# A change to a kernel

A Trainium2 kernel in raw Bass. Each change is traced through the code before it is run; then its result is given, and at the end why.

## The inputs

From the reference program:

~~~python
kernel_name = 'mk_cond_seq_d2_seqx_r8_58cd03'
~~~

The reference program's inputs, by name, type and shape:

~~~text
x: float32 [2, 512, 128]
cond_1024: float32 [2, 128]
L0_cond_ln1_g: float32 [128]
L0_cond_ln1_b: float32 [128]
L0_cond_ln2_g: float32 [128]
L0_cond_ln2_b: float32 [128]
L0_cond_ada_w: float32 [128, 768]
L0_cond_ada_b: float32 [768]
L0_cond_grid_wq: float32 [128, 128]
L0_cond_grid_wk: float32 [128, 128]
L0_cond_grid_wv: float32 [128, 128]
L0_cond_grid_wo: float32 [128, 128]
L0_cond_reg_wq: float32 [128, 128]
L0_cond_reg_wk: float32 [128, 128]
L0_cond_reg_wv: float32 [128, 128]
L0_cond_reg_wo: float32 [128, 128]
L0_cond_ent_wq: float32 [128, 128]
L0_cond_ent_wk: float32 [128, 128]
L0_cond_ent_wv: float32 [128, 128]
L0_cond_ent_wo: float32 [128, 128]
L0_cond_sem_wq: float32 [128, 128]
L0_cond_sem_wk: float32 [128, 128]
L0_cond_sem_wv: float32 [128, 128]
L0_cond_sem_wo: float32 [128, 128]
L0_cond_fus_wg: float32 [512, 4]
L0_cond_fus_bg: float32 [4]
L0_cond_fus_wo: float32 [128, 128]
L0_cond_ffn_w1: float32 [128, 512]
L0_cond_ffn_w2: float32 [512, 128]
L0_cond_ffn_w3: float32 [128, 512]
L1_cond_norm_g: float32 [128]
L1_cond_norm_b: float32 [128]
L1_cond_Wq: float32 [128, 128]
L1_cond_bq: float32 [128]
L1_cond_Wk: float32 [128, 128]
L1_cond_bk: float32 [128]
L1_cond_Wv: float32 [128, 128]
L1_cond_bv: float32 [128]
L1_cond_emb_W: float32 [128, 256]
L1_cond_emb_b: float32 [256]
L1_cond_sn_g: float32 [128]
L1_cond_sn_b: float32 [128]
L1_cond_out_W: float32 [128, 128]
L1_cond_out_b: float32 [128]
~~~

## The kernel

This version passes the check below. Parts that the changes do not touch are left out, as marked.

~~~python
from contextlib import ExitStack
import concourse.bass as bass
from concourse import mybir
F32 = mybir.dt.float32
BF16 = mybir.dt.bfloat16
ALU = mybir.AluOpType
ACT = mybir.ActivationFunctionType
AX = mybir.AxisListType
P = 128
B, S, D = 2, 512, 128
T = B * S
NT = T // P
QT = S // P
H, DH = 16, 8
G = 4
NG = H // G
F = 512
FT = F // P
# ... lines 19 to 21 left out
HALF = P // 2
# ... lines 23 to 28 left out
OUTS = 16 * 2 * 3
LOADS = 16 * 2 * 2
STEPS = 2 * B * NG
VW = 32
# ... lines 33 to 40 stand in the diff
AV_AT = (0, 2, 1, 1)
LOC_SOFT = 4
WO_AT, FOLD_AT, MT_AT = 4, 6, 11
TOKENS = 2 * NT + NT // 2
C_GAIN, C_BIAS, C_NG, C_NB, C_BK, C_COND, C_ADA, C_END = 0, 3, 6, 7, 8, 9, 11, 17
A_W, A_ID, A_GW, A_HM, A_LM, A_END = (C_END + n for n in (0, 768, 896, 1152, 1280, 1304))
R_G, R_BQ, R_BV, R_OB, R_COND, R_FB, R_END = 0, 256, 384, 512, 640, 896, 900
W_WO, W_FWO, W_FWG, W_W1, W_W3, W_W2, W_QV, W_K, W_OUT, W_END = (
    0, 512, 640, 656, 1168, 1680, 2192, 2448, 2576, 2704)
def program(nc, x, pk_a, pk_b, pk_c, rows, cst_bf, stk_c, out):
    ctx = ExitStack()
    with ctx:
# ... lines 53 to 56 left out
        qk_dram = [[nc.dram_tensor(f"qk_{t}{s}", [B * NG, G, DH, TERMS, S], BF16).ap() for s in "kq"] for t in "gs"]
        x_sb = sb("x_sb", [P, NT, D])
# ... lines 59 to 61 left out
        rw = sb("rw", [P, R_END])
# ... lines 63 to 68 left out
        prod = sb("prod", [P, 5 * NT * D])
        parts_mem = sb("parts", [P, 4, 3, B, S], BF16)
        kv = sb("kv", [P, 5, 2, NT, D])
        ql = sb("ql", [P, 2, NT, D])
# ... lines 73 to 86 left out
        ga = sb("ga", [P, 3, B])
# ... lines 88 to 91 left out
        wop = sb("wop", [P, B, 4, D + 4])
# ... lines 93 to 102 left out
        woT_sb = oev[:, :].rearrange("p (i c) -> p i c", i=4)
        ident = pa[:, A_ID:A_ID + P]
# ... lines 105 to 120 left out
        oT_sb = kvf[:, 0:2048].rearrange("p (n i c) -> p n i c", n=QT, i=4)
        xh = kvf[:, 2048:3072].rearrange("p (t d) -> p t d", t=NT)
        nT = kvf[:, 3072:4096].rearrange("p (b s) -> p b s", b=B)
# ... lines 124 to 129 left out
        u_sb = a_buf[:, 0:2].rearrange("p n g s -> p (n g s)").rearrange("p (f b s) -> p f b s", f=FT, b=B)
        kt_sb = prod[:, 0:1024].rearrange("p (t d) -> p t d", t=NT)
        qT_sb = prod[:, 1024:2048].rearrange("p (b s) -> p b s", b=B)
        hT = prod[:, 2048:3072].rearrange("p (b s) -> p b s", b=B)
        t4 = prod[:, 3072:4096].rearrange("p (b s) -> p b s", b=B)
        xgb = prod[:, 4096:5120].rearrange("p (t d) -> p t d", t=NT)
        w2g = wb[:, 0:B * F].rearrange("p (b f d) -> p b f d", b=B, f=FT)
# ... lines 137 to 152 stand in the diff
            return ps[:, i, :]
# ... lines 154 to 160 stand in the diff
            return 2 * min(j, NT) + max(j - NT, 0)
        names = """warm_in warmed x0_in x1_in pa_in pg_in wqk_in wb_in wo_in wc_in rg_in rw_in cb_in cst_in grid0_out sem0_out
          grid1_out sem1_out kv_moved out_done dve_chain act_chain gp_chain tanh_c siluT silb_ready ada_mm gr_mm ga_ready gr_ready var1 rstd1 xh1_ready xT1
# ... lines 164 to 170 stand in the diff
        sm = {n: sem(n) for n in names}
        load_done = [sem(f"load_done{u}") for u in range(4)]
        v_done = [sem(f"v_done{u}") for u in range(4)]
        m_done = [[sem(f"m_done{u}_{p}") for p in range(2)] for u in range(4)]
        def chainer(eng, s):
            count = [0]
            def link(ins):
                count[0] += 1
                ins.then_inc(s, 1)
                eng.wait_ge(s, count[0])
            return link
# ... lines 182 to 184 left out
        def _(sp):
            xs = x.rearrange("b (t p) d -> b p t d", p=P)
            sp.dma_start(x_sb[:, 0:QT, :], xs[0]).then_inc(sm["x0_in"], 16)
            sp.dma_start(pa[:, 0:A_GW], pk_a[:, 0:A_GW]).then_inc(sm["pa_in"], 16)
            sp.dma_start(wb[:, 0:512], pk_b[:, 0:512]).then_inc(sm["wqk_in"], 16)
            sp.dma_start(x_sb[:, QT:NT, :], xs[1]).then_inc(sm["x1_in"], 16)
# ... lines 191 to 193 left out
            sp.dma_start(rw[:, R_G:R_BQ], rows[:, R_G:R_BQ]).then_inc(sm["rg_in"], 16)
# ... lines 195 to 197 left out
            def parts_out(i):
# ... lines 199 to 202 left out
                for k, (j0, c, first) in enumerate(runs):
                    sp.wait_ge(sm[f"part{k + 1}"], i + 1)
                    src = parts_mem[:, n, first:first + (c if side else 1), b, :]
                    sp.dma_start(dst[:, j0:j0 + c, :], src if side else src.broadcast_to([P, c, S])) \
                        .then_inc(qk_out[ty][b], 16)
            def load(u, bg):
                for side in range(2):
                    src = qk_dram[u % 2][side].rearrange("n (p s) d j q -> n s (d j) p q", s=2)
# ... lines 211 to 213 left out
            def max_rows(step):
                u = step % 4
                sp.wait_ge(sm["mt_evac"], step + 1)
                for h in HEADS:
                    at = HALF * (h % 2) + MROW
                    sp.dma_start(stk[at:at + PARTS, u, 1, h // 2, :],
                                 mrow[PARTS * h:PARTS * (h + 1), u % 2, :]).then_inc(m_done[u][h // 2], 16)
            def neighbours():
                sp.wait_ge(sm["tok_act"], 3 * NT)
                for slot, to, at, edge, tile_to, tile_at in ((0, 1, 0, 0, 1, 0), (2, 0, 1, P - 1, 0, 1)):
                    far = P - 1 - edge
                    end = (NT - 1) * (edge > 0)
                    for dst, src in ((kv[to:to + BULK, slot], kv[at:at + BULK, 1]),
# ... lines 227 to 230 left out
                        sp.dma_start(dst, src).then_inc(sm["kv_moved"], 16)
# ... lines 232 to 239 left out
            sp.dma_start(rw[:, R_BQ:R_END], rows[:, R_BQ:R_END]).then_inc(sm["rw_in"], 16)
# ... lines 241 to 255 left out
            for pair in range(NT // 2):
                sp.wait_ge(sm["o_ready"], pair + 1)
                dst = out.rearrange("b (n t p) d -> p (b n) t d", n=2, p=P)
                sp.dma_start(dst[:, pair], x_sb[:, 2 * pair:2 * pair + 2, :]).then_inc(sm["out_done"], 16)
            sp.wait_ge(sm["out_done"], 16 * (NT // 2))
        @block.gpsimd
        def _(gp):
            link = chainer(gp, sm["gp_chain"])
# ... lines 264 to 271 left out
            gp.tensor_copy(silb[:, :, :], sil[:, 2, :].unsqueeze(2).broadcast_to([P, B, P])).then_inc(sm["silb_ready"], 1)
# ... lines 273 to 288 left out
            def split(step):
# ... lines 290 to 292 left out
                gp.wait_ge(sm["s_max"], 16 * (step + 1))
# ... lines 294 to 297 left out
                gp.tensor_tensor(r, m, mprt[:, par, :, :, 0], ALU.subtract).then_inc(sm["split_step"], 1)
# ... lines 299 to 301 left out
                gp.tensor_tensor(mprt[:, par, :, :, 2], r, mprt[:, par, :, :, 1], ALU.subtract).then_inc(sm["m_split"], 1)
# ... lines 303 to 321 left out
            def local_part(n):
# ... lines 323 to 335 left out
                elif n == LOC_SOFT:
                    gp.wait_ge(sm["loc_max"], 1)
                    gp.tensor_tensor(l5[:, 0:3, :], l5[:, 0:3, :], lsm[:, 0:1, :].broadcast_to([P, 3, NT * H]), ALU.subtract)
                    gp.tensor_tensor(l5[:, 3:5, :], l5[:, 3:5, :], lsm[:, 1:2, :].broadcast_to([P, 2, NT * H]),
                                     ALU.subtract).then_inc(sm["loc_soft"], 1)
                elif n == LOC_SOFT + 2:
                    gp.wait_ge(sm["loc_exp"], 1)
                    link(gp.tensor_tensor(lsm[:, :, :], l5[:, 0:4:3, :], l5[:, 1:5:3, :], ALU.add))
                    gp.tensor_tensor(lsm[:, 0, :], lsm[:, 0, :], l5[:, 2, :], ALU.add).then_inc(sm["loc_sum"], 1)
# ... lines 345 to 407 left out
        def max_evac(act, step, par):
            act.wait_ge(sm["mt_ready"], step + 1)
            act.activation(mrow[:, par, :], bank(7)[0:3 * G, 0:S // 2].bitcast(BF16), ACT.Copy).then_inc(sm["mt_evac"], 1)
        @block.scalar
        def _(act):
            link = chainer(act, sm["act_chain"])
            act.wait_ge(sm["pa_in"], 16)
            act.activation(sil[:, 0, :], pa[:, C_COND:C_COND + B], ACT.Tanh, scale=0.5).then_inc(sm["tanh_c"], 1)
# ... lines 416 to 422 left out
            for i in range(9):
# ... lines 424 to 428 left out
                if i >= 1:
                    b, n = (i - 1) // 4, (i - 1) % 4
                    act.wait_ge(sm["resid1"], i)
                    act.activation(parts_mem[:, n, 1, b, :], resid[(i - 1) % 4], ACT.Copy).then_inc(sm["part2"], 1)
                if i == 3:
                    nx1(1)
            def wo_evac():
                act.wait_ge(sm["woT"], 1)
                act.activation(woT_sb, bank(7).rearrange("p (i c) -> p i c", i=4), ACT.Copy).then_inc(sm["woT_sb"], 1)
            for t in range(NT):
                act.wait_ge(sm["tok_mm"], t + 1)
                bk = bank(token_bank(t))
                act.activation(ql[:, :, t, :], bk[:, 0:256].rearrange("p (a d) -> p a d", a=2), ACT.Copy, scale=SCALE) \
                    .then_inc(sm["tok_act"], 1)
                act.activation(vc[:, :, NG * (t // QT):NG * (t // QT + 1), t % QT, :],
                               bk[:, 256:512].rearrange("p (a g c) -> p a g c", a=2, g=NG), ACT.Copy) \
# ... lines 445 to 448 left out
            for j in range(NT, TOKENS):
                act.wait_ge(sm["tok_mm"], j + 1)
                src = bank(token_bank(j))
                if j < 2 * NT:
                    dst = kv[:, 1:4:2, :, j - NT, :]
                    act.activation(dst, src.rearrange("p (n a d) -> p n a d", n=2, a=2), ACT.Copy).then_inc(sm["tok_act"], 1)
                else:
                    t = 2 * (j - 2 * NT)
                    act.activation(kv[:, 4, :, t:t + 2, :], src.rearrange("p (t a d) -> p a t d", t=2, a=2), ACT.Copy) \
# ... lines 458 to 462 left out
            def o_evac(n):
                act.wait_ge(sm["a_free"], 4 * n + 2)
                act.wait_ge(sm["ot_ready"], n + 1)
                act.activation(oev[:, :], bank(6), ACT.Copy).then_inc(sm["o_evac"], 1)
            def step(n):
                for kt in range(QT):
                    if 4 * n + kt >= A_BUFS:
                        act.wait_ge(sm["a_free"], 4 * n + kt - A_BUFS + 3)
                    for pos, h in enumerate(HEADS):
                        act.wait_ge(sm["st_ready"], 16 * n + 4 * kt + pos + 1)
                        act.activation(a_buf[:, (4 * n + kt) % A_BUFS, h, :], bank(st_bank(n, kt, pos)), ACT.Exp) \
                            .then_inc(sm["st_free"], 1)
                        if kt == 1 and pos == 3:
                            o_evac(n)
                            if n + 1 < STEPS:
                                max_evac(act, n + 1, (n + 1) % 2)
# ... lines 479 to 489 stand in the diff
            for n in range(STEPS):
                step(n)
# ... lines 492 to 498 stand in the diff
                act.wait_ge(sm["h_mm"], 2 * n + 1)
                if n >= 2:
                    act.wait_ge(sm["h_v"], n - 1)
                act.activation(th[:, n % 2], bank(2 + 2 * (n % 2)), ACT.Tanh, scale=0.5).then_inc(sm["h_tanh"], 1)
            def nx3(b):
                act.wait_ge(sm["xT3"], b + 1)
                act.activation(nT[:, b, :], bank(LAST[b][0]), ACT.Identity, scale=pa[:, C_NG:C_NG + 1],
                               bias=pa[:, C_NB:C_NB + 1]).then_inc(sm["nx3"], 1)
            def k_exp(b):
                act.wait_ge(sm["k_max"], b + 1)
                act.activation(kx[:, b, :], bank(LAST[b][2]), ACT.Exp, bias=ksm[:, b, 2:3],
                               accum_out=ksm[:, b, 3:4]).then_inc(sm["k_exp"], 1)
            def v_copy(b):
                act.wait_ge(sm["qv_mm"], 2 * (b + 1))
                act.activation(v_sb[:, QT * b:QT * (b + 1), :], bank(LAST[b][1]).rearrange("p (t d) -> p t d", t=QT),
                               ACT.Copy).then_inc(sm["v_ready"], 1)
            def q_exp(b):
                act.wait_ge(sm["q_max"], b + 1)
                qb = q_sb[:, QT * b:QT * (b + 1), :]
                act.activation(qb, qb, ACT.Exp).then_inc(sm["q_exp"], 1)
            def k_copy(b):
                act.wait_ge(sm["kt_mm"], b + 1)
                act.activation(kt_sb[:, QT * b:QT * (b + 1), :], bank(LAST[b][2]).rearrange("p (t d) -> p t d", t=QT),
                               ACT.Copy).then_inc(sm["kt_sb"], 1)
            def q_copy(b):
                act.wait_ge(sm["qT"], b + 1)
                act.activation(qT_sb[:, b, :], bank(LAST[b][0]), ACT.Copy).then_inc(sm["qT_sb"], 1)
            def h4(b):
                act.wait_ge(sm["xT4"], b + 1)
                act.activation(hT[:, b, :], bank(LAST[b][0]), ACT.Identity, scale=ga[:, 2, b:b + 1],
                               bias=ba[:, 2, b:b + 1]).then_inc(sm["h4"], 1)
                act.wait_ge(sm["h4"], b + 1)
# ... lines 531 to 550 stand in the diff
            h_tanh(1, 2)
            h_tanh(1, 3)
            nx3(0)
            k_exp(0)
# ... lines 555 to 567 left out
        def _(dve):
            link = chainer(dve, sm["dve_chain"])
            def normalise(k, t, dst, src):
                return dve.tensor_scalar(dst, src, mv[:, k, t, 0:1], rstd[:, k, t:t + 1], ALU.subtract, ALU.mult)
            dve.memset(parts_mem[:, 0, 0, 0, :], 0.0).then_inc(sm["warm_in"], 1)
            def stats1(b):
                dve.wait_ge(sm[f"x{b}_in"], 16)
                for t in range(QT * b, QT * (b + 1)):
                    ins = dve.bn_stats(bst[:, t, :], x_sb[:, t, :])
                link(ins)
# ... lines 578 to 582 left out
            link(dve.scalar_tensor_tensor(sil[:, 1, :], sil[:, 0, :], 1.0, pa[:, C_COND:C_COND + B], ALU.add, ALU.mult))
            dve.tensor_scalar(sil[:, 2, :], sil[:, 1, :], 0.5, None, ALU.mult).then_inc(sm["siluT"], 1)
            dve.wait_ge(sm["var1"], 1)
            dve.wait_ge(sm["rstd1"], 1)
            for t in range(QT):
                normalise(0, t, xh1[:, t, :], x_sb[:, t, :]).then_inc(sm["xh1_ready"], 1)
# ... lines 589 to 596 left out
            dve.tensor_tensor(ba[:, :, :], ba[:, :, :], ada[:, 3:6, :], ALU.add).then_inc(sm["ga_ready"], 1)
            stats1(1)
            def second_norm():
                dve.wait_ge(sm["var1"], 2)
                dve.wait_ge(sm["rstd1"], 2)
                for t in range(QT, NT):
                    normalise(0, t, xh1[:, t, :], x_sb[:, t, :]).then_inc(sm["xh1_ready"], 1)
            for i in range(8):
# ... lines 605 to 608 left out
                dve.scalar_tensor_tensor(resid[i % 4], bank(4 + n), SCALE if n % 2 else 1.0, parts_mem[:, n, 0, b, :],
                                         ALU.mult, ALU.subtract).then_inc(sm["resid1"], 1)
                if 1 <= i <= 4:
                    dve.wait_ge(sm["resid1"], i)
                    dve.wait_ge(sm["part2"], i)
                    dve.tensor_tensor(parts_mem[:, i - 1, 2, 0, :], resid[i - 1], parts_mem[:, i - 1, 1, 0, :],
                                      ALU.subtract).then_inc(sm["part3"], 1)
                if i == 0:
                    second_norm()
            def row_max(step, r):
# ... lines 619 to 621 left out
                dve.tensor_reduce(mneg[:, step % 2, r:r + 1], bank(s_bank(step, r)), AX.X, ALU.max, negate=True) \
                    .then_inc(sm["s_max"], 1)
            def o_inv(n):
                t7 = bank(7).rearrange("p (n c) -> p n c", c=VW)
                dve.wait_ge(sm["ot_ready"], n + 2)
                dve.reciprocal(orec[:, :].unsqueeze(2), t7[:, :, DH:DH + 1]).then_inc(sm["o_rec"], 1)
            def o_norm(n, ty, slot):
                t4d = bank(7).rearrange("p (q h c) -> p q h c", q=QT, c=VW)
                dve.wait_ge(sm["o_rec"], n + 1)
                dst = o_sb[:, ty, :, slot, :].rearrange("p q (h d) -> p q h d", d=DH)
                inv = orec[:, :].rearrange("p (q h) -> p q h", q=QT).unsqueeze(3).broadcast_to([P, QT, G, DH])
                dve.tensor_tensor(dst, t4d[:, :, :, 0:DH], inv, ALU.mult).then_inc(sm["o_norm"], 1)
            def fold(k):
                i, n, bk = ((0, 3, 6), (3, 1, 7))[k // 3]
                src = bank(bk)[:, 0:n * (D + 4)].rearrange("p (i c) -> p i c", i=n)
                b = k % 3
                if k == 0:
                    dve.wait_ge(sm["fold_mm"], 1)
                if b < B:
                    dve.tensor_tensor(wop[:, b, i:i + n, 0:D], src[:, :, 0:D],
                                      gr[:, b:b + 1, 0:D].broadcast_to([P, n, D]), ALU.mult)
                else:
                    ins = dve.tensor_copy(wop[:, :, i:i + n, D:D + 4],
                                          src[:, :, D:D + 4].unsqueeze(1).broadcast_to([P, B, n, 4]))
                if k == 5:
                    ins.then_inc(sm["fold_sb"], 1)
                    dve.wait_ge(sm["fold_sb"], 1)
                    dve.memset(bank(6), 1.0).then_inc(sm["primed"], 1)
            def gate_rows():
                dve.wait_ge(sm["gr_mm"], 1)
                dve.wait_ge(sm["rg_in"], 16)
                link(dve.tensor_tensor(gr[:, :, :], bank(6).rearrange("p (b c) -> p b c", b=B),
                                       rw[:, R_G:R_G + 256].unsqueeze(1).broadcast_to([P, B, 256]), ALU.add))
                dve.tensor_scalar(gr[:, :, D:2 * D], gr[:, :, D:2 * D], 0.5, None, ALU.mult).then_inc(sm["gr_ready"], 1)
# ... lines 656 to 662 left out
                        fold(k)
            def step_max(n):
                ahead = n + 2 < STEPS
# ... lines 666 to 674 stand in the diff
                        link(dve.tensor_tensor(lsm[:, :, :], l5[:, 0:4:3, :], l5[:, 1:5:3, :], ALU.max))
                        dve.tensor_tensor(lsm[:, 0, :], lsm[:, 0, :], l5[:, 2, :], ALU.max).then_inc(sm["loc_max"], 1)
# ... lines 677 to 714 stand in the diff
                    ins = dve.bn_stats(bst[:, QT * b + t, :], src[:, t, :])
                link(ins)
                for t in range(QT):
                    ins = dve.bn_aggr(mv[:, k, QT * b + t, :], bst[:, QT * b + t, :])
                ins.then_inc(ready, 1)
            def xhat(k, b, src, var, inv, ready):
                dve.wait_ge(inv, b + 1)
                dve.wait_ge(var, b + 1)
                for t in range(QT):
                    normalise(k, QT * b + t, xh[:, QT * b + t, :], src[:, t, :]).then_inc(ready, 1)
            def tiles(b):
                return x_sb[:, QT * b:QT * (b + 1), :]
            def early_stats2(b):
                dve.wait_ge(sm["x1_step"], 16 * b + 8)
                for t in range(2):
                    dve.bn_stats(bst[:, QT * b + t, :], tiles(b)[:, t, :])
            def stats2(b):
                dve.wait_ge(sm["x1_step"], 16 * (b + 1))
                norm_stats(1, b, tiles(b), sm["var2"], done=2)
# ... lines 734 to 741 stand in the diff
                dve.scalar_tensor_tensor(hv[:, n % 2], th[:, n % 2], 1.0, bank(2 + 2 * (n % 2)), ALU.add, ALU.mult) \
                    .then_inc(sm["h_v"], 1)
                dve.wait_ge(sm["h_v"], n + 1)
                dve.wait_ge(sm["h_mm"], 2 * n + 2)
                dve.tensor_tensor(u_sb[:, f, b, :], hv[:, n % 2], bank(3 + 2 * (n % 2)), ALU.mult).then_inc(sm["u_ready"], 1)
            def x2(b):
                dve.wait_ge(sm["y_mm"], b + 1)
                dve.tensor_tensor(tiles(b), bank(6).rearrange("p (t d) -> p t d", t=QT), tiles(b), ALU.add) \
# ... lines 750 to 754 left out
            def k_max(b):
                k = ksm[:, b, :]
                dve.wait_ge(sm["k_mm"], b + 1)
                bk = pa[:, C_BK:C_BK + 1]
                link(dve.tensor_reduce(k[:, 0:1], bank(LAST[b][2]), AX.X, ALU.max, negate=True))
                dve.scalar_tensor_tensor(k[:, 2:3], k[:, 0:1], bk, bk, ALU.subtract, ALU.add).then_inc(sm["k_max"], 1)
            def heads(b):
                return q_sb[:, QT * b:QT * (b + 1), :].rearrange("p t (h d) -> p (t h) d", d=DH)
            def q_max(b):
                dve.wait_ge(sm["qv_mm"], 2 * b + 1)
                qh = bank(LAST[b][0]).rearrange("p (g d) -> p g d", d=DH)
                link(dve.tensor_reduce(qmx[:, b, :], qh, AX.X, ALU.max))
                dve.tensor_tensor(heads(b), qh, qmx[:, b, :].unsqueeze(2).broadcast_to([P, QT * H, DH]), ALU.subtract) \
                    .then_inc(sm["q_max"], 1)
            def q_sums(b):
                dve.wait_ge(sm["q_exp"], b + 1)
                link(dve.tensor_reduce(qsm[:, b, :], heads(b), AX.X, ALU.add))
                link(dve.reciprocal(qsm[:, b, :], qsm[:, b, :]))
            def context(b):
                dve.wait_ge(sm["k_exp"], b + 1)
                link(dve.reciprocal(ksm[:, b, 4:5], ksm[:, b, 3:4]))
                dve.wait_ge(sm["ctx_mm"], b + 1)
                dve.scalar_tensor_tensor(ctx_sb[:, b, :], bank(LAST[b][1])[:, 0:D], ksm[:, b, 4:5], hmask,
                                         ALU.mult, ALU.mult).then_inc(sm["ctx_sb"], 1)
            def y4(b):
                dve.wait_ge(sm["yl_mm"], b + 1)
                yb = xh[:, QT * b:QT * (b + 1), :]
                dve.tensor_tensor(yb.rearrange("p t (h d) -> p (t h) d", d=DH),
                                  bank(LAST[b][2]).rearrange("p (g d) -> p g d", d=DH),
                                  qsm[:, b, :].unsqueeze(2).broadcast_to([P, QT * H, DH]), ALU.mult) \
                    .then_inc(sm["y4_done"], 1)
            def stats4(b):
                dve.wait_ge(sm["y4_done"], b + 1)
                norm_stats(3, b, xh[:, QT * b:QT * (b + 1), :], sm["var4"])
            def xh4(b):
                xhat(3, b, xh[:, QT * b:QT * (b + 1), :], sm["var4"], sm["rstd4"], sm["xh4_ready"])
            def silu4(b):
                dve.wait_ge(sm["h4_tanh"], b + 1)
                dve.scalar_tensor_tensor(t4[:, b, :], t4[:, b, :], 1.0, hT[:, b, :], ALU.add, ALU.mult) \
                    .then_inc(sm["u4"], 1)
            def result(b):
                dve.wait_ge(sm["gb_ready"], b + 1)
                for half in range(2):
                    t = slice(QT * b + 2 * half, QT * b + 2 * half + 2)
# ... lines 799 to 824 stand in the diff
            xh3(0)
            ffn(1, 2)
            ffn(1, 3)
# ... lines 828 to 848 left out
        def _(pe):
# ... lines 850 to 852 left out
            for _ in range(WARM):
# ... lines 854 to 861 left out
            def transposes(bk, src, dst, ready, base):
                for t in range(QT):
                    pe.wait_ge(ready, base + t + 1)
                    ins = pe.transpose(bank(bk)[:, P * t:P * (t + 1)], src[:, base + t, :], ident)
                ins.then_inc(dst, 1)
# ... lines 867 to 897 left out
            def keep_warm(bk, n):
                for _ in range(n):
                    pe.matmul(bank(bk)[:, 0:2 * P], ident_b, cb[:, 0:2 * P], start=True, stop=True)
# ... lines 901 to 912 left out
            def wo_transposes():
                pe.wait_ge(sm["wo_in"], 16)
                for i in range(4):
                    ins = pe.transpose(bank(7)[:, P * i:P * (i + 1)], wc[:, W_WO + P * i:W_WO + P * (i + 1)], ident)
                ins.then_inc(sm["woT"], 1)
            def wo_fold():
                pe.wait_ge(sm["woT_sb"], 1)
                pe.wait_ge(sm["gr_ready"], 1)
                for i in range(4):
                    dst = bank(6 + i // 3)[:, (D + 4) * (i % 3):(D + 4) * (i % 3 + 1)]
                    pe.matmul(dst[:, 0:D], woT_sb[:, i, :], wc[:, W_FWO:W_FWO + D], start=True, stop=True)
                    ins = pe.matmul(dst[:, D:D + 4], woT_sb[:, i, :], wc[:, W_FWG + 4 * i:W_FWG + 4 * (i + 1)],
                                    start=True, stop=True)
                ins.then_inc(sm["fold_mm"], 1)
            def score(step, r):
# ... lines 928 to 930 left out
                if step >= 2:
                    pe.wait_ge(sm["s_max"], 16 * step + r + 1 - (2 if 16 * (step - 2) + r < 2 else 3))
                elif half == 0 and 16 * step + r >= 4:
                    pe.wait_ge(sm["s_max"], 16 * step + r - 2)
# ... lines 935 to 944 left out
                        ins.then_inc(sm["s_ready"], 1)
            def score_t(step, kt, h):
                u, half, pair = step % 4, h % 2, h // 2
# ... lines 948 to 955 stand in the diff
                    ins.then_inc(sm["st_ready"], 1)
            def score_t_diag(step, kt, h, f):
                half = h % 2
                if step % 2 == 0:
                    at, part = diag_part(half, kt, f, True)
                    ins = pe.matmul(bank(st_bank(step, kt, HEADS.index(h)))[:, at], ident_h(half, f), part,
                                    start=False, stop=f == 1)
                    if f == 1:
                        ins.then_inc(sm["st_ready"], 1)
            def weighted(step, kt):
                u = step % 4
                pe.wait_ge(sm["st_free"], 16 * step + 4 * kt + 4)
                if kt == 0:
                    pe.wait_ge(v_done[u], step // 4 + 1)
                    pe.wait_ge(sm["o_evac"], step + 1)
                for h in range(G):
                    ins = pe.matmul(bank(6)[VW * h:VW * (h + 1), :], vb[:, u, kt, h, :],
                                    a_buf[:, (4 * step + kt) % A_BUFS, h, :], start=kt == 0, stop=kt == QT - 1)
                ins.then_inc(sm["a_free"], 1)
            def o_back(n):
                if n + 1 < STEPS:
                    pe.wait_ge(sm["mt_evac"], n + 2)
                else:
                    pe.wait_ge(sm["o_norm"], n)
                pe.wait_ge(sm["o_evac"], n + 1)
                for q in range(QT):
                    ins = pe.transpose(bank(7)[:, P * q:P * (q + 1)], oev[:, P * q:P * (q + 1)], ident)
                ins.then_inc(sm["ot_ready"], 1)
            def max_t(step):
                pe.wait_ge(sm["m_split"], step + 1)
                if step >= 2:
                    pe.wait_ge(sm["o_norm"], step - 1)
                elif step == 1:
                    pe.wait_ge(sm["mt_evac"], 1)
                for q in range(QT):
                    ins = pe.transpose(bank(7)[0:PARTS * G, HALF * q:HALF * (q + 1)].bitcast(BF16),
                                       mprt[:, step % 2, q].rearrange("p h c -> p (h c)"), ident_b)
                ins.then_inc(sm["mt_ready"], 1)
# ... lines 994 to 1005 left out
            for i in range(4 * G):
# ... lines 1007 to 1012 left out
                if i == MT_AT:
                    pe.wait_ge(sm["fold_sb"], 1)
                    max_t(0)
            pe.wait_ge(sm["tok_act"], token_done(TOKENS))
            pe.wait_ge(sm["s_max"], 2 * 4 * G)
            for h in HEADS:
                if h % 2 == 1:
                    pe.wait_ge(m_done[0][h // 2], 32)
                score_t(0, 0, h)
                for f in range(2):
                    score_t_diag(0, 0, h, f)
            def out_t(t):
                b, q = t // QT, t % QT
# ... lines 1026 to 1053 stand in the diff
                s, t = (n + 2, 4 * kt + j), (n, kt + 1, HEADS[j])
                if kt == QT - 1:
                    t = (n + 1, 0, HEADS[j])
                    if n + 1 < STEPS and j % 2 == 0:
                        pe.wait_ge(m_done[(n + 1) % 4][j // 2], 32 * ((n + 1) // 4 + 1))
                ahead, more = n + 2 < STEPS, t[0] < STEPS
                if ahead:
                    score(*s)
                if more:
                    score_t(*t)
                for f in range(2):
                    if ahead:
# ... lines 1066 to 1076 stand in the diff
                elif n > 0:
                    weighted(n - 1, QT - 1)
            def step(n):
                for kt in range(QT):
                    if kt == 0 and n + 2 < STEPS:
                        pe.wait_ge(load_done[(n + 2) % 4], LOADS * ((n + 2) // 4 + 1))
                    for j in range(G):
# ... lines 1084 to 1096 stand in the diff
                if n >= 2:
                    pe.wait_ge(sm["u_ready"], n - 1)
                for k, w in enumerate((W_W1, W_W3)):
                    pe.matmul(bank(2 + 2 * (n % 2) + k), wc[:, w + P * f:w + P * (f + 1)], nT[:, b, :],
                              start=True, stop=True).then_inc(sm["h_mm"], 1)
            def ffn_out(b, f):
# ... lines 1103 to 1108 stand in the diff
                    ins = pe.matmul(bank(6)[:, P * t:P * (t + 1)], u_sb[:, f, b, P * t:P * (t + 1)],
                                    w2g[:, b, f, :], start=f == 0 and t == 0,
                                    stop=f == FT - 1 and t == QT - 1)
                if f == FT - 1:
                    ins.then_inc(sm["y_mm"], 1)
            def kqv(b):
                x0, x1, x2 = LAST[b]
                pe.wait_ge(sm["nx3"], b + 1)
                pe.wait_ge(sm["nx2"], B)
                pe.wait_ge(sm["bias_ready"], 1)
                pe.matmul(bank(x2), wc[:, W_K:W_K + D], nT[:, b, :], start=True, stop=True).then_inc(sm["k_mm"], 1)
                for n in range(2):
                    dst = bank((x0, x1)[n])
                    pe.matmul(dst, ones_b[:, :], brow[:, n, :], start=True, stop=False)
                    for t in range(QT):
                        ins = pe.matmul(dst[:, P * t:P * (t + 1)], nT[:, b, P * t:P * (t + 1)],
                                        wc[:, W_QV + D * n:W_QV + D * (n + 1)], start=False, stop=t == QT - 1)
                    ins.then_inc(sm["qv_mm"], 1)
            def k_back(b):
                pe.wait_ge(sm["k_exp"], b + 1)
                for t in range(QT):
                    ins = pe.transpose(bank(LAST[b][2])[:, P * t:P * (t + 1)], kx[:, b, P * t:P * (t + 1)], ident)
                ins.then_inc(sm["kt_mm"], 1)
            def q_back(b):
                pe.wait_ge(sm["q_exp"], b + 1)
                for t in range(QT):
                    ins = pe.transpose(bank(LAST[b][0])[:, P * t:P * (t + 1)], q_sb[:, QT * b + t, :], ident)
                ins.then_inc(sm["qT"], 1)
            def context(b):
                pe.wait_ge(sm["kt_sb"], b + 1)
                pe.wait_ge(sm["v_ready"], b + 1)
                for t in range(QT):
                    ins = pe.matmul(bank(LAST[b][1])[:, 0:D], kt_sb[:, QT * b + t, :], v_sb[:, QT * b + t, :],
# ... lines 1142 to 1150 left out
            def last_product(b):
                pe.wait_ge(sm["u4"], b + 1)
                pe.wait_ge(sm["wz_ready"], 1)
                for half in range(2):
                    for j in range(2):
                        t = 2 * half + j
                        ins = pe.matmul(bank(LAST[b][1 - half])[:, P * j:P * (j + 1)], t4[:, b, P * t:P * (t + 1)],
# ... lines 1158 to 1186 stand in the diff
            out_product(7)
            h_products(0, 2)
# ... lines 1189 to 1200 stand in the diff
            for f in range(FT):
                ffn_out(1, f)
            xT3(0)
# ... lines 1204 to 1214 left out
            keep_warm(5, 24)
            xT4(0)
            keep_warm(5, 6)
            xT4(1)
            last_product(0)
            keep_warm(5, 4)
            last_product(1)
def _constants():
# ... lines 1223 to 1248 left out
    ahead = np.concatenate([(diag + i[None, :] - i[:, None])[:HALF, :HALF]] * 2, 0)
# ... lines 1250 to 1293 left out
~~~

## The check

Each version is built for the chip and then run in the instruction-level simulator with its race detector on. The run must end, and the outputs must be finite and agree with the reference within bounds. A version can fail by a data race, a semaphore race, a deadlock, NaN or inf, wrong values, a read of memory that it has not written, or a refusal by the build. The simulator fills memory that was never written with NaN and refuses most reads of bytes that still belong to an earlier tile.

## Change 1, to the kernel above

~~~diff
--- before.py
+++ after.py
@@ -33,8 +33,8 @@
 WARM = 15
 WARM_S = 8
 A_BUFS = 3
-T_AT = (5, 7, 9, 11)
-O_AT = (10, 11)
+PAIRED = STEPS - 2
+FREE_ST = 16 * PAIRED + 4
 BULK = 112
 HEADS = (1, 0, 3, 2)
 BACK_AT = (2, 3)
@@ -137,16 +137,16 @@
         wzg = wb[:, B * F:B * (F + D)].rearrange("p (b d) -> p b d", b=B)
         brem = wb[:, B * (F + D):B * (F + D) + 2 * D]
         small = ql[:, 0].rearrange("p t d -> p (t d)")
-        gate = small[:, 0:32].rearrange("p (k j c) -> p k j c", k=NT // 2, j=2)
-        gate_r = small[:, 32:48].rearrange("p (k n j) -> p k n j", k=NT // 2, n=2)
-        gate_3 = small[:, 48:80].rearrange("p (k j c) -> p k j c", k=NT // 2, j=2)
+        gate = small[:, 0:32].rearrange("p (b t c) -> p b t c", b=B, t=QT)
+        gate_r = small[:, 32:48].rearrange("p (b n t) -> p b n t", b=B, n=2)
         qmx = small[:, 96:224].rearrange("p (b c) -> p b c", b=B)
         qsm = small[:, 224:352].rearrange("p (b c) -> p b c", b=B)
         ksm = small[:, 352:368].rearrange("p (b c) -> p b c", b=B)
         cgb = small[:, 368:624].rearrange("p (b d) -> p b d", b=B)
         cgh = small[:, 624:880].rearrange("p (b d) -> p b d", b=B)
-        OUT_BANKS = ((0, 1, 7), (2, 3, 4), (0, 1, 6), (0, 1, 7))
-        OW = D + 4
+        P_BANK = (1, 0, 2, 3, 7, 0, 1, 7)
+        LG_BANK = (0, 6)
+        OUT_T = (0, 1, 0, 1, 0, 4, 5, 7)
         LAST = ((0, 1, 7), (2, 3, 4))
         ps = ctx.enter_context(nc.psum_tensor("ps", [P, 8, 512], F32))
         def bank(i):
@@ -154,7 +154,8 @@
         def s_bank(step, r):
             return r % 2 + 2 * (r // 2 % 2) if step < 2 else (16 * (step - 2) + r) % 3
         def st_bank(step, kt, pos):
-            return 3 + (16 * step + 4 * kt + pos) % 3
+            tile = 16 * step + 4 * kt + pos
+            return 3 + tile % 3 if tile < FREE_ST else 2 + (tile - FREE_ST) % 4
         def token_bank(j):
             return 2 + j if j < 4 else 4 + j % 2
         def token_done(j):
@@ -164,7 +165,7 @@
           nx_ready nxs_ready qk_mm part1 resid1 part2 part3 tok_mm tok_act ones_set
           primed s_ready s_max split_step m_split mt_ready mt_evac st_ready st_free a_free o_evac ot_ready o_norm o_rec
           loc_scores loc_max loc_soft loc_exp loc_sum loc_inv loc_out
-          woT woT_sb fold_mm fold_sb oT oT_sb p_mm logits gate_exp x1_step
+          woT woT_sb fold_mm fold_sb oT oT_sb p_mm lg_mm logits gate_exp x1_step
           var2 rstd2 xh2_ready xT2 nx2 h_mm h_tanh h_v u_ready y_mm x2_done
           var3 rstd3 xh3_ready xT3 nx3 qv_mm k_mm q_max q_exp k_max k_exp kt_mm kt_sb ctx_mm ctx_sb qT qT_sb
           yl_mm var4 rstd4 xh4_ready xT4 h4 h4_tanh u4 z_mm o_ready gb_ready w2_ready wz_ready v_ready bias_ready y4_done""".split()
@@ -479,11 +480,11 @@
                     if n == LOC_SOFT + 2 and kt == 0:
                         act.wait_ge(sm["loc_soft"], 1)
                         act.activation(ls[:, :], ls[:, :], ACT.Exp).then_inc(sm["loc_exp"], 1)
-                    if n == STEPS - 1 and kt == 3:
+                    if n == STEPS - 1 and kt == 1:
                         gate_exp(0)
-            def gate_exp(k):
-                act.wait_ge(sm["logits"], k + 1)
-                act.activation(gate[:, k], gate[:, k], ACT.Exp).then_inc(sm["gate_exp"], 1)
+            def gate_exp(b):
+                act.wait_ge(sm["logits"], b + 1)
+                act.activation(gate[:, b], gate[:, b], ACT.Exp).then_inc(sm["gate_exp"], 1)
             act.wait_ge(sm["grid1_out"], OUTS)
             act.wait_ge(sm["sem1_out"], OUTS)
             act.wait_ge(sm["primed"], 1)
@@ -492,7 +493,7 @@
             o_evac(STEPS)
             def nx2(b):
                 act.wait_ge(sm["xT2"], b + 1)
-                act.activation(nT[:, b, :], bank((5, 0)[b]), ACT.Identity, scale=ga[:, 1, b:b + 1],
+                act.activation(nT[:, b, :], bank(1), ACT.Identity, scale=ga[:, 1, b:b + 1],
                                bias=ba[:, 1, b:b + 1]).then_inc(sm["nx2"], 1)
             def h_tanh(b, f):
                 n = FT * b + f
@@ -531,20 +532,14 @@
                 act.activation(t4[:, b, :], hT[:, b, :], ACT.Tanh, scale=0.5).then_inc(sm["h4_tanh"], 1)
             def o_copy(t):
                 act.wait_ge(sm["oT"], t + 1)
-                act.activation(oT_sb[:, t % QT], bank(5 + t % 2 * 2).rearrange("p (i c) -> p i c", i=4), ACT.Copy) \
+                act.activation(oT_sb[:, t % QT], bank(OUT_T[t]).rearrange("p (i c) -> p i c", i=4), ACT.Copy) \
                     .then_inc(sm["oT_sb"], 1)
+            for t in range(QT, NT):
+                o_copy(t)
             gate_exp(1)
-            o_copy(4)
-            o_copy(5)
-            o_copy(6)
-            o_copy(7)
             nx2(0)
-            gate_exp(2)
-            h_tanh(0, 0)
-            h_tanh(0, 1)
-            gate_exp(3)
-            h_tanh(0, 2)
-            h_tanh(0, 3)
+            for f in range(FT):
+                h_tanh(0, f)
             nx2(1)
             h_tanh(1, 0)
             h_tanh(1, 1)
@@ -666,9 +661,9 @@
                 for r in range(4 * G):
                     if ahead:
                         row_max(n + 2, r)
-                    if r == (12 if ahead else 10):
+                    if ahead and r == 12:
                         o_inv(n)
-                    if r == (13 if ahead else 11):
+                    if ahead and r == 13:
                         o_norm(n, (n + 1) % 2, (n + 1) // 2)
                     if n == LOC_SOFT and r == 3:
                         dve.wait_ge(sm["loc_scores"], 1)
@@ -677,38 +672,32 @@
                     if n == LOC_SOFT + 5 and r == 3:
                         dve.wait_ge(sm["loc_sum"], 1)
                         dve.reciprocal(lsm[:, :, :], lsm[:, :, :]).then_inc(sm["loc_inv"], 1)
-                    if n == STEPS - 2 and r in T_AT:
-                        t = T_AT.index(r)
-                        dve.wait_ge(sm["oT"], t + 1)
-                        dve.tensor_copy(oT_sb[:, t], bank(t % 2).rearrange("p (i c) -> p i c", i=4)) \
-                            .then_inc(sm["oT_sb"], 1)
-            def gate_logits(k):
-                g, g3 = gate[:, k], gate_3[:, k]
-                b0, _, b3 = OUT_BANKS[k]
+            def o_take(t):
+                dve.wait_ge(sm["oT"], t + 1)
+                dve.tensor_copy(oT_sb[:, t], bank(OUT_T[t]).rearrange("p (i c) -> p i c", i=4)).then_inc(sm["oT_sb"], 1)
+            def gate_logits(b):
+                g = gate[:, b]
+                lg = bank(LG_BANK[b])[:, 0:4 * QT].rearrange("p (t c) -> p t c", t=QT)
+                dve.wait_ge(sm["lg_mm"], b + 1)
+                link(dve.tensor_tensor(g, lg, rw[:, R_FB:R_FB + 4].unsqueeze(1).broadcast_to([P, QT, 4]), ALU.add))
+                link(dve.tensor_reduce(gate_r[:, b, 0], g, AX.X, ALU.max))
+                dve.tensor_tensor(g, g, gate_r[:, b, 0].unsqueeze(2).broadcast_to([P, QT, 4]), ALU.subtract) \
+                    .then_inc(sm["logits"], 1)
+            def gates(b):
+                g = gate[:, b]
+                dve.wait_ge(sm["gate_exp"], b + 1)
+                link(dve.tensor_reduce(gate_r[:, b, 1], g, AX.X, ALU.add))
+                link(dve.reciprocal(gate_r[:, b, 1], gate_r[:, b, 1]))
+                link(dve.tensor_tensor(g, g, gate_r[:, b, 1].unsqueeze(2).broadcast_to([P, QT, 4]), ALU.mult))
+            def x1_pair(k):
                 dve.wait_ge(sm["p_mm"], 2 * (k + 1))
-                first3 = ps[:, b0:b0 + 2, 0:3 * OW].rearrange("p j (i c) -> p j c i", i=3)
-                fourth = bank(b3)[:, 0:2 * OW].rearrange("p (j c) -> p j c", j=2)
-                dve.tensor_reduce(g, first3[:, :, D:OW, :], AX.X, ALU.add)
-                link(dve.tensor_tensor(g3, fourth[:, :, D:OW], rw[:, R_FB:R_FB + 4].unsqueeze(1).broadcast_to([P, 2, 4]),
-                                       ALU.add))
-                link(dve.tensor_tensor(g, g, g3, ALU.add))
-                link(dve.tensor_reduce(gate_r[:, k, 0], g, AX.X, ALU.max))
-                dve.tensor_tensor(g, g, gate_r[:, k, 0].unsqueeze(2).broadcast_to([P, 2, 4]), ALU.subtract) \
-                    .then_inc(sm["logits"], 1)
-            def x1_pair(k):
-                g = gate[:, k]
-                dve.wait_ge(sm["gate_exp"], k + 1)
-                link(dve.tensor_reduce(gate_r[:, k, 1], g, AX.X, ALU.add))
-                link(dve.reciprocal(gate_r[:, k, 1], gate_r[:, k, 1]))
-                link(dve.tensor_tensor(g, g, gate_r[:, k, 1].unsqueeze(2).broadcast_to([P, 2, 4]), ALU.mult))
                 for m in range(8):
                     j, i = m % 2, m // 2
                     t = 2 * k + j
                     if m >= 2:
                         dve.wait_ge(sm["x1_step"], 8 * k + m - 1)
-                    src = bank(OUT_BANKS[k][j])[:, OW * i:OW * i + D] if i < 3 else \
-                        bank(OUT_BANKS[k][2])[:, OW * j:OW * j + D]
-                    dve.scalar_tensor_tensor(x_sb[:, t, :], src, g[:, j, i:i + 1], x_sb[:, t, :], ALU.mult, ALU.add) \
+                    dve.scalar_tensor_tensor(x_sb[:, t, :], bank(P_BANK[t])[:, P * i:P * (i + 1)],
+                                             gate[:, t // QT, t % QT, i:i + 1], x_sb[:, t, :], ALU.mult, ALU.add) \
                         .then_inc(sm["x1_step"], 1)
             def norm_stats(k, b, src, ready, done=0):
                 for t in range(done, QT):
@@ -734,8 +723,20 @@
             def xh2(b):
                 xhat(1, b, tiles(b), sm["var2"], sm["rstd2"], sm["xh2_ready"])
             l5 = ls[:, :].rearrange("p (n c) -> p n c", n=5)
-            for n in range(STEPS):
+            for n in range(STEPS - 2):
                 step_max(n)
+            o_take(0)
+            o_take(1)
+            o_inv(STEPS - 2)
+            o_norm(STEPS - 2, (STEPS - 1) % 2, (STEPS - 1) // 2)
+            o_take(2)
+            o_take(3)
+            gate_logits(0)
+            gates(0)
+            o_inv(STEPS - 1)
+            o_norm(STEPS - 1, STEPS % 2, STEPS // 2)
+            x1_pair(0)
+            early_stats2(0)
             def ffn(b, f):
                 n = FT * b + f
                 dve.wait_ge(sm["h_tanh"], n + 1)
@@ -799,26 +800,22 @@
                     dve.wait_ge(sm["z_mm"], 2 * b + half + 1)
                     z = bank(LAST[b][1 - half])[:, 0:2 * D].rearrange("p (t d) -> p t d", t=2)
                     dve.tensor_tensor(x_sb[:, t, :], z, xgb[:, t, :], ALU.add).then_inc(sm["o_ready"], 1)
-            gate_logits(0)
-            x1_pair(0)
-            gate_logits(1)
             o_inv(STEPS)
             o_norm(STEPS, 1, B * NG)
-            early_stats2(0)
             x1_pair(1)
             stats2(0)
+            gate_logits(1)
             xh2(0)
-            gate_logits(2)
+            gates(1)
             x1_pair(2)
             early_stats2(1)
             ffn(0, 0)
+            x1_pair(3)
+            stats2(1)
             ffn(0, 1)
-            gate_logits(3)
-            x1_pair(3)
+            xh2(1)
             ffn(0, 2)
-            stats2(1)
             ffn(0, 3)
-            xh2(1)
             x2(0)
             ffn(1, 0)
             ffn(1, 1)
@@ -948,8 +945,10 @@
                 at = HALF * half
                 pos = HEADS.index(h)
                 tile = 16 * step + 4 * kt + pos
+                if tile == FREE_ST:
+                    pe.wait_ge(sm["s_max"], 16 * STEPS)
                 if tile >= 3:
-                    pe.wait_ge(sm["st_free"], tile - 2)
+                    pe.wait_ge(sm["st_free"], tile - (2 if tile <= FREE_ST else 3))
                 ins = pe.matmul(bank(st_bank(step, kt, pos)), stk[at:at + MROW + PARTS, u, 0, pair, P * kt:P * (kt + 1)],
                                 stk[at:at + MROW + PARTS, u, 1, pair, :], start=True, stop=u % 2 == 1)
                 if u % 2 == 1:
@@ -1026,28 +1025,36 @@
                 if t == 0:
                     pe.wait_ge(sm["loc_out"], 1)
                     pe.wait_ge(sm["s_max"], 16 * STEPS)
+                elif t in (2, 3):
+                    pe.wait_ge(sm["oT_sb"], t - 1)
                 elif t == QT:
+                    pe.wait_ge(sm["x1_step"], 8)
                     pe.wait_ge(sm["o_norm"], STEPS + 1)
-                elif t not in (1, QT + 1):
-                    pe.wait_ge(sm["oT_sb"], t - 1)
                 def tile(ty):
                     first = b * NG + 1
                     return o_sb[:, ty, q, first:first + NG, :].rearrange("p g c -> p (g c)")
                 srcs = [tile(0), o_loc[:, 0, t, :], o_loc[:, 1, t, :], tile(1)]
                 for i, src in enumerate(srcs):
-                    ins = pe.transpose(bank((t % 2, 5 + t % 2 * 2)[b])[:, P * i:P * (i + 1)], src, ident)
+                    ins = pe.transpose(bank(OUT_T[t])[:, P * i:P * (i + 1)], src, ident)
                 ins.then_inc(sm["oT"], 1)
+            def out_logits(b):
+                pe.wait_ge(sm["oT_sb"], QT * (b + 1))
+                for t in range(QT):
+                    for i in range(4):
+                        ins = pe.matmul(bank(LG_BANK[b])[:, 4 * t:4 * (t + 1)], oT_sb[:, t, i, :], wop[:, b, i, D:D + 4],
+                                        start=i == 0, stop=i == 3)
+                ins.then_inc(sm["lg_mm"], 1)
             def out_product(t):
-                k, j = t // 2, t % 2
-                pe.wait_ge(sm["oT_sb"], (QT, QT, NT, NT)[k])
-                if k == 0:
-                    pe.wait_ge(sm["o_norm"], STEPS)
-                elif k >= 2:
-                    pe.wait_ge(sm["x1_step"], 8 if k == 2 else 24)
-                    pe.wait_ge(sm["o_evac"], STEPS + 1)
+                if t == 1:
+                    pe.wait_ge(sm["logits"], 1)
+                elif 2 <= t < 4:
+                    pe.wait_ge(sm["st_free"], 16 * STEPS - 6 + t)
+                elif t == 6:
+                    pe.wait_ge(sm["nx2"], 1)
+                elif t == 7:
+                    pe.wait_ge(sm["x1_step"], 24)
                 for i in range(4):
-                    bk, c = (OUT_BANKS[k][j], OW * i) if i < 3 else (OUT_BANKS[k][2], OW * j)
-                    ins = pe.matmul(bank(bk)[:, c:c + OW], oT_sb[:, t % QT, i, :], wop[:, t // QT, i, :],
+                    ins = pe.matmul(bank(P_BANK[t])[:, P * i:P * (i + 1)], oT_sb[:, t % QT, i, :], wop[:, t // QT, i, 0:D],
                                     start=True, stop=True)
                 ins.then_inc(sm["p_mm"], 1)
             def score_pair(n, kt, j):
@@ -1066,11 +1073,17 @@
                         score_diag(*s, f)
                     if more:
                         score_t_diag(*t, f)
-                r = 4 * kt + j
-                if n == STEPS - 2 and r in T_AT:
-                    out_t(T_AT.index(r))
-                elif n == STEPS - 1 and r in O_AT:
-                    out_product(O_AT.index(r))
+            def turned_pair(n, kt, j):
+                t = (n, kt + 1) if kt < QT - 1 else (n + 1, 0)
+                if t[0] == STEPS:
+                    return
+                if kt == QT - 1:
+                    pe.wait_ge(m_done[t[0] % 4][j // 2], 32 * (t[0] // 4 + 1))
+                score_t(*t, HEADS[j])
+                score_t(*t, HEADS[j + 1])
+                for f in range(2):
+                    score_t_diag(*t, HEADS[j], f)
+                    score_t_diag(*t, HEADS[j + 1], f)
             def weighted_behind(n, kt):
                 if kt > 0:
                     weighted(n, kt - 1)
@@ -1084,13 +1097,39 @@
                         score_pair(n, kt, j)
                         if j == AV_AT[kt]:
                             weighted_behind(n, kt)
-                        if (kt, j) == (BACK_AT if n + 1 < STEPS else (2, 0)):
+                        if (kt, j) == BACK_AT:
                             o_back(n)
-                    if kt == 0 and n + 1 < STEPS:
+                    if kt == 0:
                         max_t(n + 1)
-            for n in range(STEPS):
+            def last_steps():
+                n = STEPS - 2
+                for kt in range(QT):
+                    turned_pair(n, kt, 0)
+                    weighted_behind(n, kt)
+                    turned_pair(n, kt, 2)
+                    if kt == 0:
+                        max_t(n + 1)
+                    if kt == 2:
+                        o_back(n)
+                    out_t(kt)
+                n = STEPS - 1
+                for kt in range(QT):
+                    turned_pair(n, kt, 0)
+                    weighted_behind(n, kt)
+                    turned_pair(n, kt, 2)
+                    if kt == 0:
+                        out_logits(0)
+                    if kt == 1:
+                        out_product(0)
+                    if kt == 2:
+                        o_back(n)
+                        out_product(1)
+                out_product(2)
+                weighted(n, QT - 1)
+                out_product(3)
+            for n in range(STEPS - 2):
                 step(n)
-            weighted(STEPS - 1, QT - 1)
+            last_steps()
             def h_products(b, f):
                 n = FT * b + f
                 pe.wait_ge(sm["nx2"], b + 1)
@@ -1103,6 +1142,7 @@
                 pe.wait_ge(sm["u_ready"], FT * b + f + 1)
                 if f == 0:
                     pe.wait_ge(sm["w2_ready"], b + 1)
+                    pe.wait_ge(sm["logits"], B)
                     if b > 0:
                         pe.wait_ge(sm["x2_done"], b)
                 for t in range(QT):
@@ -1158,29 +1198,26 @@
                                         wzg[:, b, :], start=True, stop=True)
                     ins.then_inc(sm["z_mm"], 1)
             def xT2(b):
-                pe.wait_ge(sm["oT_sb"], NT)
-                transposes((5, 0)[b], xh, sm["xT2"], sm["xh2_ready"], QT * b)
+                pe.wait_ge(sm["x1_step"], (8, 32)[b])
+                transposes(1, xh, sm["xT2"], sm["xh2_ready"], QT * b)
             def xT3(b):
                 transposes(LAST[b][0], xh, sm["xT3"], sm["xh3_ready"], QT * b)
             def xT4(b):
                 transposes(LAST[b][0], xh, sm["xT4"], sm["xh4_ready"], QT * b)
             pe.wait_ge(sm["wc_in"], 16)
-            for t in range(2, QT):
-                out_product(t)
-            pe.wait_ge(sm["x1_step"], 8)
             pe.wait_ge(sm["o_evac"], STEPS + 1)
             for q in range(QT):
                 ins = pe.transpose(bank(7)[:, P * q:P * (q + 1)], oev[:, P * q:P * (q + 1)], ident)
             ins.then_inc(sm["ot_ready"], 1)
+            keep_warm(6, 4)
             for t in range(QT, NT):
                 out_t(t)
-            pe.wait_ge(sm["oT_sb"], NT)
-            keep_warm(5, 8)
+            keep_warm(6, 8)
+            out_logits(1)
             out_product(4)
             out_product(5)
-            keep_warm(5, 4)
             xT2(0)
-            keep_warm(7, 8)
+            keep_warm(4, 6)
             h_products(0, 0)
             h_products(0, 1)
             out_product(6)
@@ -1189,12 +1226,11 @@
             ffn_out(0, 0)
             h_products(0, 3)
             ffn_out(0, 1)
+            keep_warm(7, 8)
+            xT2(1)
             ffn_out(0, 2)
-            keep_warm(7, 8)
+            h_products(1, 0)
             ffn_out(0, 3)
-            xT2(1)
-            keep_warm(7, 8)
-            h_products(1, 0)
             h_products(1, 1)
             h_products(1, 2)
             h_products(1, 3)
~~~

### Trace

1. Hunks in order:
   - Constants: `T_AT`/`O_AT` go, `PAIRED=14` and `FREE_ST=228` come in (STEPS=16).
   - Views: `gate` and `gate_r` are per batch; `P_BANK`, `LG_BANK`, `OUT_T` replace `OUT_BANKS`.
   - `st_bank`: banks 3–5 below tile 228, then banks 2–5.
   - New semaphore `lg_mm`.
   - ACT: `gate_exp(0)` moves to step 15, kt 1; `nx2` reads bank 1; `o_copy` uses `OUT_T`; tail reordered.
   - DVE: `o_inv`/`o_norm` only when `ahead`; new `o_take`, `gate_logits(b)`, `gates(b)`; `x1_pair` reads `P_BANK`; order changed.
   - PE: new waits in `score_t`, `out_t`, `out_product`; new `out_logits`, `turned_pair`, `last_steps`; `ffn_out` waits `logits` 2; `xT2` uses bank 1; tail reordered.

2. Entry into the new bank ring. Tile 228 is (14,1,pos 0), bank 2. Its wait `s_max` ≥ 256 covers every row maximum on banks 0–2. Tile 229 goes to bank 3, last held by tile 225; it waits `tile - 3` = 226, meaning tiles 0..225 are freed. Tile 230: bank 4, old tile 226, wait 227. Tile 231: bank 5, old tile 227, wait 228. Tile 232: bank 2 again, old tile 228, wait 229. The rule is therefore that tile k is freed when `st_free` reaches k+1. `weighted` agrees: `16 * step + 4 * kt + 4` is one past pos 3.

3. Could `last_steps` deadlock around `max_t(15)` and `o_back(14)`? `o_back(14)` waits `mt_evac` 16, which ACT gives at step 14, kt 1, pos 3, after `o_evac(14)`. `o_evac(14)` waits `a_free` 58. From the printed waits (`4n + kt` for reuse of three buffers) this count sits two above the weighted count, so 56 products are needed, up to `weighted(13,3)`, issued at kt 0. `ot_ready` 15 follows from `o_back(13)`. No cycle there.

4. `out_t(0)` uses bank 0 after `s_max` 256; `out_t(2)` and `out_t(3)` wait `oT_sb` 1 and 2 before reusing banks 0 and 1. Their `o_sb` slots 1–4 need `o_norm` through n=8, and `max_t(15)` has already waited `o_norm` 14. DVE takes 0 and 1, does `o_norm(14)`, then takes 2 and 3, matching PE order (`o_back(14)` precedes `out_t(2)`).

5. `out_logits(0)` waits `oT_sb` 4, so banks 0 and 1 are both copied out. Its groups run one after another in bank 0. Does `start` on a later t destroy an earlier result? The Trainium skill's PSUM page says `first_mm` clears bits and not data, and each earlier group is already finished, so its sums stay. `gate_exp(0)` at step 15, kt 1 needs `logits` 1, whose product was issued at kt 0 before any PE wait on kt 1's probabilities; no hang.

6. `out_product(0)`: bank 1, free by `oT_sb` 4. `out_product(1)`: bank 0, waits `logits` 1, after the logits read.

7. `out_product(2)` writes `P_BANK[2]` = bank 2 with the wait `st_free` ≥ `16 * STEPS - 6 + t` = 256−6+2 = 252. Which tile last holds bank 2? Tiles with (tile−228)%4 = 0: 228, 232, ..., 248, 252. Tile 252 is 16·15+4·3+0, that is (15,3,pos 0), and it exists: `turned_pair(15, 2, 0)` issues it. By step 2 it is freed at 253. The wait at 252 covers only tiles 0..251.

8. Does another wait on PE cover tile 252 before `out_product(2)`?
   - At kt 3 both `turned_pair` calls return at `t[0] == STEPS`.
   - `weighted_behind(15,3)` is `weighted(15,2)`, waiting 240+8+4 = 252.
   - `o_back(15)` waits `o_norm` 15 and `o_evac` 16; ACT issues `o_evac(15)` at kt 1.
   - `out_product(1)` waits `logits` 1, also long before kt 3.
   - The wait of 256, in `weighted(15,3)`, stands after `out_product(2)`.
   
   None orders ACT's `act.activation(a_buf[...], bank(st_bank(n, kt, pos)), ACT.Exp)` for tile 252 before the matmul into bank 2.

9. Is the order closed from ACT's side? Exp of (15,3) waits `a_free` 63, satisfied by `weighted(15,0)`, and its own `st_ready` 253. Neither concerns `out_product(2)`. When `st_free` hits 252, ACT may begin reading tile 252 in bank 2 while PE, at that same count, starts writing `bank(2)[:, 0:128]`. The PSUM page states that a TensorE write and a ScalarE read on one bank and quadrant collide, and the columns here overlap as well. Values would also be at risk, since PE could overwrite the scores before Exp takes them.

10. `out_product(3)`: bank 3, tile 253, formula 253, needing 254. Here `weighted(15,3)` has waited 256 just before, so the short count does no harm. The same short count on t=2 is uncovered.

11. Remaining places.
    - `out_t(5)` and `out_t(6)` use banks 4 and 5, covered by that 256. `out_t(4)` on bank 0 waits `x1_step` 8. `out_t(7)` on bank 7 follows `o_norm` 17.
    - `h_products(0,0)` on banks 2 and 3 follows `nx2` 1, which lies behind `xh2(0)` and hence `x1_step` 16.
    - `keep_warm(7, 8)` before `xT2(1)` overwrites `out_product(7)`: `ffn_out(0, 1)` waits `u_ready` 2, and DVE reaches `ffn(0, 1)` only after `stats2(1)` waits `x1_step` 32, so the bank has been read.
    - `ffn_out` on bank 6 waits `logits` 2, closing against the `LG_BANK[1]` read.

12. The one surviving fault is step 7's: bank 2 written by PE with only 252 releases awaited, while ACT's read of tile 252 is release 253. It needs no unlucky schedule to be unordered, since no semaphore path joins the two accesses. Wrong values would be a later consequence. The forecast is a data race on PSUM bank 2 in the last step.

Verdict before the run: it fails with a data race (chance of passing: 4 in 100).

### Result

The version failed with a data race.

~~~text
PsumBankConflict: PSUM bank conflict (core 0): PE WRITE(ps) and the earlier Activation READ(ps) both use PSUM bank 2, partitions 0-31, and nothing orders them: the earlier instruction is Activation instruction #335 and engine PE is only synchronized with Activation instructions through #334.
Prior Instruction I-1342 : ACT Activation wait:S[st_ready]>=253 out=[dt.float32@parts_set+512:[[6144, 128], [1, 512]]] in=[dt.float32@ps_set+1024:[[4096, 128], [1, 512]], 0, 1, 0] func=ActivationFunctionType.Exp  update:S[st_free]++1
Current Instruction I-4711 :  PE Matmult wait:S[st_free]>=252 out=[dt.float32@ps_set+1024:[[4096, 128], [1, 128]]] in=[dt.float32@wop_set:[[1056, 128], [1, 128]], dt.float32@kv_set+1024:[[10240, 128], [1, 128]]] start_tensor_calc=True stop_tensor_calc=True tile_size=(128, 128) tile_position=(0, 0) 
~~~

## Trying a fix

Steps 7 to 10 found this: PE's wait `S[st_free]>=252` lets I-4711 write bank 2 while I-1342, Activation instruction #335 reading tile 252, is unordered. A repair can await releases 253 and 254 for `t` 2 and 3; correcting the shared offset supplies both.

~~~diff
--- before.py
+++ after.py
@@ -1049,5 +1049,5 @@
                     pe.wait_ge(sm["logits"], 1)
                 elif 2 <= t < 4:
-                    pe.wait_ge(sm["st_free"], 16 * STEPS - 6 + t)
+                    pe.wait_ge(sm["st_free"], 16 * STEPS - 5 + t)
                 elif t == 6:
                     pe.wait_ge(sm["nx2"], 1)
~~~

The wait becomes 253 for `t` 2 and 254 for `t` 3, each one past the tile that last held its bank. A deadlock is unlikely: release 253 needs the scores issued by `turned_pair(15, 2, 0)` and `a_free` 63 from `weighted(15, 0)`, both earlier on PE. The remaining risk is a second fault hidden in the reordered tail; the printed waits for banks 0, 1, 6 and 7 appear sufficient. Chance of passing: 88 in 100.

The patched version failed with a data race.

~~~text
PsumBankConflict: PSUM bank conflict (core 0): PE WRITE(ps) and the earlier DVE READ(ps) both use PSUM bank 7, partitions 0-31, and nothing orders them: the earlier instruction is DVE instruction #353 and engine PE is only synchronized with DVE instructions through #348. Two engines may not access one 2048-byte PSUM bank within the same 32-partition quadrant at the same time, reads included and whether or not their bytes overlap (here partitions 0-127 on DVE and 0-127 on PE): the bank is one single-ported RAM per partition and the hardware does not arbitrate. On trn2 the NEFF runs to completion and NRT reports TRAINIUM_NC_ERROR_TYPE_PSUM_COLLISION (NRT_EXEC_COMPLETED_WITH_ERR, code 1004), a colliding read can return corrupted data and a colliding Activation or DVE write is mostly dropped; measured for every pairing of a PE write, an Activation read or write and a DVE read or write in one block, clean across quadrants and across banks. Order the two with a semaphore wait, or put them on different banks. (neuron-cc's scheduler fences such pairs, in a pass concourse does not run; Tile s
~~~

### A second try, on top of the first

The bank 2 conflict is gone; another fault that it hid now shows. The message, cut before its instruction lines, has PE writing bank 7 after DVE read #353, synchronized only through #348. If #348 is the subtraction raising `logits` to 1, `gates(0)` takes 349 to 351, `o_inv(STEPS - 1)` 352 and `o_norm(STEPS - 1)` 353. The write is then likely the last transposes of `oev`, which wait only for `wc_in` and `o_evac`. The change removed `pe.wait_ge(sm["x1_step"], 8)` before them, whose steps followed that normalisation on DVE. The repair must order the write after the normalisation: its sixteenth `o_norm`, count `STEPS`. Later bank 7 writes in `out_t(7)`, `out_product(7)` and `keep_warm(7, 8)` already have later DVE counts.

~~~diff
--- before.py
+++ after.py
@@ -1206,4 +1206,5 @@
                 transposes(LAST[b][0], xh, sm["xT4"], sm["xh4_ready"], QT * b)
             pe.wait_ge(sm["wc_in"], 16)
+            pe.wait_ge(sm["o_norm"], STEPS)
             pe.wait_ge(sm["o_evac"], STEPS + 1)
             for q in range(QT):
~~~

Count 16 of `o_norm` arrives after the last printed DVE read of bank 7 before these transposes. It needs `gate_exp` 1 and the `ot_ready` given by `o_back(15)`, both issued earlier, so the wait should not deadlock. What could still fail is another hazard further on in the reordered tail or in left-out lines; the printed counts for banks 0, 1, 4 and 6 appear to close. Chance of passing: 86 in 100.

The patched version passed the check.

The runs bear out both faults: with the first edit alone the bank 2 conflict is gone, and with the second added the check passes. Both edits cure, though the patched version was not run on a chip. `out_product(2)` now waits for one more Exp, and the `oev` transposes wait for `o_norm`. The first try's "banks 0, 1, 6 and 7 appear sufficient" was false for bank 7.

## Why change 1 failed

The rule is that two engines may not use one PSUM bank and quadrant unordered; it comes from the message and from the Trainium skill's PSUM page. By that page a chip raises `PSUM_COLLISION` if the accesses overlap in time. In bank 2 the columns overlap too, so unread scores can be overwritten.

Before the change, `out_product(2)` ran after `weighted(STEPS - 1, QT - 1)`, whose wait is 256, and `st_bank` kept the tiles counted by `st_free` in banks 3 to 5.

The same rule decides bank 7: the tail's transposes write all of it, while `o_inv(STEPS - 1)` and `o_norm(STEPS - 1, ...)` read it. The second message is cut before it names the write; these transposes are the first printed PE write to bank 7 after `o_back(STEPS - 1)`. `o_evac` counts ACT's copies of bank 6 and says nothing of those DVE reads. Before the change at least two waits protected them: `pe.wait_ge(sm["o_norm"], STEPS)` in `out_product` for its first pair, and `x1_step` 8 in the tail.

The trace in hindsight. The forecast of a data race on bank 2 was right; steps 7 to 9 decided it.

Step 12 is false: "The one surviving fault is step 7's". The first try's run showed a second race, on bank 7, once the first was gone. Step 11 tested `out_t(7)` and `keep_warm(7, 8)` on that bank but not the transposes of `oev` before them. The patched version orders that write and lacks the fault.

Step 3's offset of two was inferred from printed waits, its source being left out.

To carry over. When work is moved ahead of a later wait or onto a reused PSUM bank, find the last access to the bank by each other engine, work out the count its semaphore shows once that access is done (k+1 for tile k of `st_free`), and check that some wait left before the write orders the write after it. List the waits that a removed block gave to later writers as well.
